# A change to a kernel

A Trainium2 kernel in Tile. Each change is traced through the code before it is run; then its result is given, and at the end why.

## The kernel

This version passes the check below. Parts that the changes do not touch are left out, as marked.

~~~python
import math
from contextlib import ExitStack
import numpy as np
import concourse.bass as bass
import concourse.tile as tile
from concourse import mybir
from concourse._compat import with_exitstack
from concourse.masks import make_block_diagonal, make_identity
F32 = mybir.dt.float32
BF16 = mybir.dt.bfloat16
AF = mybir.ActivationFunctionType
ALU = mybir.AluOpType
AX = mybir.AxisListType
PSUM = bass.MemoryType.PSUM
P = 128
T = 2048
NT = T // P
D = 512
NC = D // P
HEADS, HD = 16, 32
TB = 512
NTB = T // TB
# ... lines 23 to 25 left out
K2 = T // 8
# ... lines 27 to 31 left out
def two_layer_kernel(ctx: ExitStack, tc: tile.TileContext, a: dict, out: bass.AP):
    nc = tc.nc
    V, S, G, PE = nc.vector, nc.scalar, nc.gpsimd, nc.tensor
    cpool = ctx.enter_context(tc.tile_pool(name="consts", bufs=1))
    keep = ctx.enter_context(tc.tile_pool(name="keep", bufs=1))
    def const(shape, name, pool=cpool, dtype=F32):
        return pool.tile(shape, dtype, tag=name, name=name)
# ... lines 39 to 41 left out
    G.memset(eps5, 1e-5)
    eps_h = const([P, 1], "eps_h")
    G.memset(eps_h, HD * 1e-6)
    eps_d = const([P, 1], "eps_d")
    G.memset(eps_d, D * 1e-6)
    eps6 = const([P, 1], "eps6")
    G.memset(eps6, 1e-6)
    score = const([P, NT], "score", keep)
    mv2 = const([P, NT, 2], "mv2", keep)
    xn_d = tc.dram_tile([T, D], F32, name="xn_d")
    res_d = tc.dram_tile([T, D], F32, name="res_d")
    def load(eng, dst, src):
        eng.dma_start(out=dst, in_=src)
    def layernorm_stats(pool, dst, src, name):
        st = pool.tile([P, 6], F32, tag="bnst", name=name)
        V.bn_stats(out=st, in_=src)
        V.bn_aggr(out=dst, in_=st)
    def rsqrt_into(dst, var, eps, scale=1.0):
        S.activation(dst, var, AF.Sqrt, bias=eps, scale=scale)
        V.reciprocal(dst, dst)
    def normed(b, xr, pool):
        rs = pool.tile([P, 4], F32, tag="rs2", name=f"rs2_{b}")
        rsqrt_into(rs, mv2[:, 4 * b : 4 * b + 4, 1], eps5)
        for i in range(4):
            t = 4 * b + i
            xt, rows = xr[i], slice(t * P, (t + 1) * P)
            xn = pool.tile([P, D], F32, tag="xn2", name=f"xn2_{t}")
            V.tensor_scalar(xn, xt, mv2[:, t, 0:1], rs[:, i : i + 1], ALU.subtract, ALU.mult)
            load(nc.sync, xn_d[rows, :], xn)
            sj = pool.tile([P, D], F32, tag="sj", name=f"sj_{t}", bufs=1)
            V.scalar_tensor_tensor(
                sj, xn, 1.0, wr, ALU.mult, ALU.mult, accum_out=score[:, t : t + 1]
# ... lines 74 to 81 stand in the diff
    def vcopy(o, i):
        V.tensor_copy(o, i)
    def scopy(o, i):
        S.copy(o, i)
    wq_in = ExitStack()
    wq_pool = wq_in.enter_context(tc.tile_pool(name="wqp", bufs=1, side="right"))
    w_qk = const([P, NC, 2 * D], "w_qk", wq_pool)
    w_d = tc.dram_tile([E, T], F32, name="w_d")
    with ExitStack() as l0:
        xp = l0.enter_context(tc.tile_pool(name="xp", bufs=1, side="right"))
        w0 = l0.enter_context(tc.tile_pool(name="w0", bufs=1))
        def weight(name, shape, src, pool=w0):
            t = const(shape, name, pool)
            load(nc.sync, t, src)
# ... lines 96 to 99 left out
        with ExitStack() as p1:
            w1 = p1.enter_context(tc.tile_pool(name="w1", bufs=1))
            wk1 = p1.enter_context(tc.tile_pool(name="wk1", bufs=2))
            ps_kv = p1.enter_context(tc.tile_pool(name="ps_kv", bufs=1, space=PSUM))
            ps1 = p1.enter_context(tc.tile_pool(name="ps1", bufs=2, space=PSUM))
            kc = "(c p) o -> p c o"
            x = {}
            def load_x(t):
                x[t] = wk1.tile([P, D], F32, tag="x", name=f"x_{t}", bufs=8)
                load(nc.sync, x[t], a["x"][t * P : (t + 1) * P, :])
# ... lines 110 to 112 left out
            kb = weight("kb", [P, D], a["k_b"].partition_broadcast(P), w1)
# ... lines 114 to 121 left out
            make_block_diagonal(nc, bmask, HD)
            tie = const([P, E, E], "tie", w1)
            G.memset(tie, 1.0)
            G.affine_select(
                out=tie, in_=tie, pattern=[[1, E], [-1, E]], compare_op=ALU.is_gt, fill=0.0,
                base=0, channel_multiplier=0,
# ... lines 128 to 191 left out
                pk = ps1.tile([P, D], F32, tag="mm", name=f"pk_{t}")
# ... lines 193 to 196 left out
                pv = ps1.tile([P, D], F32, tag="mm", name=f"pv_{t}")
# ... lines 198 to 211 left out
                pg = ps1.tile([P, E], F32, tag="tr", name=f"pg_{t}")
# ... lines 213 to 222 left out
            for g in range(NC):
                V.tensor_tensor(bd[:, g, :], kv[g][:, 0:P], bmask, ALU.mult)
                ks = wk1.tile([P, 1], F32, tag="ks", name=f"ks_{g}")
# ... lines 226 to 234 left out
                wp = ps1.tile([E, TB], F32, tag="tr", name=f"wp_{q}")
# ... lines 236 to 242 left out
        with ExitStack() as p3:
            wk = p3.enter_context(tc.tile_pool(name="wk3", bufs=2, reuse_waits="tile"))
            ps_acc = p3.enter_context(
                tc.tile_pool(name="ps_acc", bufs=1, space=PSUM, reuse_waits="tile")
            )
            ps = p3.enter_context(tc.tile_pool(name="ps3", bufs=7, space=PSUM, reuse_waits="tile"))
            def mm(name):
                return ps.tile([P, TB], F32, tag="mm", name=name)
# ... lines 251 to 255 left out
            class Head:
# ... lines 257 to 284 left out
                def latent(self):
                    b = self.b
                    pl = mm(f"pl_{b}")
# ... lines 288 to 304 left out
                def steps(self):
                    last = self.projected(0)
# ... lines 307 to 309 left out
                    for g in range(1, NC):
# ... lines 311 to 313 left out
                        last = this
# ... lines 315 to 322 left out
            for b in range(NTB):
# ... lines 324 to 329 left out
                acc = ps_acc.tile([P, TB], F32, tag="acc", name=f"acc_{b}")
                for e in range(E):
# ... lines 332 to 336 left out
                    for j in range(2):
                        hb = slice(j * P, (j + 1) * P)
                        pg = mm(f"eg_{b}_{e}_{j}")
                        PE.matmul(pg, rwgT[:, e, hb], xl, start=True, stop=True)
                        pa = mm(f"ea_{b}_{e}_{j}")
                        PE.matmul(pa, rw1T[:, e, hb], xw, start=True, stop=True)
                        h = wk.tile([P, TB], F32, tag="h", name=f"h_{b}_{e}_{j}", bufs=3)
                        glu(pa, pg, h, f"e{b}_{e}_{j}")
                        PE.matmul(
                            acc, rw2T[:, j, e, :], h,
# ... lines 347 to 351 left out
                scopy(accT, acc)
                xr = []
                for i in range(TB // P):
                    t = b * (TB // P) + i
                    xr.append(wk.tile([P, D], F32, tag="xr", name=f"xr_{t}", bufs=4))
                    load(nc.sync, xr[i], res_d[t * P : (t + 1) * P, :])
                for i in range(TB // P):
                    t = b * (TB // P) + i
                    tok = slice(i * P, (i + 1) * P)
                    po = mm(f"po_{b}_{i}")
                    for g in range(NC):
                        PE.matmul(po, atT[:, g, tok], o_wT[:, g, :], start=g == 0, stop=False)
                    for j in range(2):
                        PE.matmul(po, sh[:, j, tok], sw2T[:, j, :], start=False, stop=False)
                    PE.matmul(po, accT[:, tok], WuT, start=False, stop=True)
                    V.tensor_tensor(xr[i], po, xr[i], ALU.add)
                    layernorm_stats(wk, mv2[:, t, :], xr[i], f"st2_{t}")
                normed(b, xr, wk)
    l1 = ctx.enter_context(tc.tile_pool(name="l1", bufs=1, reuse_waits="tile"))
    ident_b = const([P, P], "ident_b", l1, BF16)
    vcopy(ident_b, ident)
    mask = const([P, 3, P], "mask", l1)
    maskT = const([P, 2, P], "maskT", l1)
    mask_b = const([P, 3, P], "mask_b", l1, BF16)
    for m in (mask, maskT):
        G.memset(m, 0.0)
    for m, step, mult in (
        (mask[:, 0, :], 1, -1), (mask[:, 2, :], -1, 1), (maskT[:, 0, :], -1, 1), (maskT[:, 1, :], 1, -1)
    ):
        G.affine_select(
            out=m, in_=m, pattern=[[step, P]], compare_op=ALU.is_ge, fill=NEG, base=0,
            channel_multiplier=mult,
        )
    vcopy(mask_b, mask)
    ones_b = const([P, P], "ones_b", l1, BF16)
    G.memset(ones_b, 1.0)
    ones_f = const([P, HD], "ones_f", l1)
    G.memset(ones_f, 1.0)
    idx = const([P, 2], "idx", l1, mybir.dt.int32)
    gate = const([P, 2], "gate", l1)
# ... lines 392 to 397 stand in the diff
    negT = const([P, NC, T], "negT", qkv, BF16)
    parts = []
    for n in range(2):
# ... lines 401 to 407 stand in the diff
        mx = wk.tile([P, NC, 4, 3], F32, tag="mx", name=f"mx_{i}")
        for g in range(NC):
            lo = 0
            for c in range(nch):
                w = nb // nch + (c < nb % nch)
# ... lines 413 to 440 stand in the diff
        pn = parts[i % 2]
        vcopy(pn[:, :, :, 0], nm)
        V.tensor_tensor(pn[:, :, :, 1], nm, pn[:, :, :, 0], ALU.subtract)
        tn = ps_t.tile([P, NC, P], BF16, tag=ttag, name=f"tn_{i}")
        for g in range(NC):
            PE.transpose(tn[:, g, :], pn[:, g].rearrange("p h d -> p (h d)"), ident_b)
        scopy(negT[:, :, i * P : (i + 1) * P], tn)
    class Steps:
        def __init__(self, tiles, rate, **kw):
            self.tiles, self.kw = list(tiles), kw
            self.steps, self.now, self.rate, self.owed = iter(()), -1, rate, 0.0
            self.busy = False
        def some(self, below=NT):
            self.owed += self.rate
            while self.owed >= 1.0 - 1e-6:
                if not self.one(below):
                    self.owed = 0.0
                else:
                    self.owed -= 1.0
        def one(self, below=NT):
            while self.now < below:
                if next(self.steps, False) is not False:
                    return True
                self.busy = False
                if not self.tiles or self.tiles[0] >= below:
                    return False
                self.now, self.busy = self.tiles.pop(0), True
                self.steps = maxima(self.now, **self.kw)
            return False
        def left(self):
            return self.tiles or self.busy
        def upto(self, below):
            while self.one(below):
                pass
    def rows_of(j):
        return bass.IndirectOffsetOnAxis(ap=idx[:, j : j + 1], axis=0)
    def gather(dst, src, j):
        G.indirect_dma_start(out=dst, out_offset=None, in_=src[:, :], in_offset=rows_of(j))
    tight = dict(space=PSUM, reuse_waits="tile")
    with ExitStack() as p4:
        w4 = p4.enter_context(tc.tile_pool(name="w4", bufs=1, side="right", reuse_waits="tile"))
# ... lines 482 to 490 stand in the diff
            xnq[t] = xq.tile([P, D], F32, tag="xn", name=f"xnq_{t}")
            load(nc.sync, xnq[t], xn_d[t * P : (t + 1) * P, :])
        load_xn(0)
        load(nc.sync, w_v, a["w_qkv"][:, 2 * D : 3 * D].rearrange("(c p) o -> p c o", p=P))
        load_xn(1)
        cosg = const([P, NT, 2, HD], "cosg", w4)
        sing = const([P, NT, 2, HD], "sing", w4)
        gam = const([P, 2, 2, HD], "gam", w4)
        HH = HD // 2
        for tab, src in ((cosg, "cos1"), (sing, "sin1")):
            load(S, tab[:, :, 0, :], a[src])
        for j, n in enumerate(("q_gamma", "k_gamma")):
            load(S, gam[:, 0, j, :], a[n].partition_broadcast(P))
            load(S, gam[:, 1, j, 0:HH], a[n][HH:HD].partition_broadcast(P))
            load(S, gam[:, 1, j, HH:HD], a[n][0:HH].partition_broadcast(P))
        V.tensor_scalar_mul(gam[:, :, 1, :], gam[:, :, 1, :], math.sqrt(HD))
        for h, tab in enumerate((cosg, sing)):
            for j in (1, 0):
                G.tensor_tensor(
                    tab[:, :, j, :], tab[:, :, 0, :],
                    gam[:, h, j].unsqueeze(1).to_broadcast([P, NT, HD]), ALU.mult,
                )
        def turned(t):
            xn = xnq.pop(t)
            if t + 2 < NT:
                load_xn(t + 2)
            xnt = wk.tile([P, NC, P], F32, tag="xnt", name=f"xnt_{t}")
            transpose4(ps_t, lambda c: xn[:, c * P : (c + 1) * P], xnt, f"tr2_{t}", scopy)
            return xnt
        def normed_qk(t, pp):
            qk = wk.tile([P, 2, HEADS, HD], F32, tag="qk", name=f"qk_{t}")
            t1 = wk.tile([P, 2, HEADS, HD], F32, tag="t1", name=f"t1_{t}", bufs=1)
            rr = wk.tile([P, 2, HEADS], F32, tag="rr", name=f"rr_{t}")
            for j in range(2):
                S.activation(t1[:, j].rearrange("p h d -> p (h d)"), pp[j], AF.Square)
            V.tensor_reduce(rr, t1, AX.X, ALU.add)
            rsqrt_into(rr, rr, eps_h)
            for j in range(2):
                V.tensor_tensor(
                    qk[:, j], pp[j].rearrange("p (h d) -> p h d", d=HD),
                    rr[:, j].unsqueeze(2).to_broadcast([P, HEADS, HD]), ALU.mult,
                )
            V.tensor_tensor(
                t1, qk, cosg[:, t].unsqueeze(2).to_broadcast([P, 2, HEADS, HD]), ALU.mult
            )
            t2 = wk.tile([P, 2, HEADS, HD], F32, tag="t2", name=f"t2_{t}", bufs=1)
            for lo, s0 in ((0, HH), (HH, 0)):
                V.tensor_tensor(
                    t2[:, :, :, lo : lo + HH], qk[:, :, :, s0 : s0 + HH],
                    sing[:, t, :, lo : lo + HH].unsqueeze(2).to_broadcast([P, 2, HEADS, HH]),
                    ALU.mult,
# ... lines 542 to 554 stand in the diff
            G.affine_select(
                out=before, in_=before, pattern=[[-1, P]], compare_op=ALU.is_gt, fill=0.0,
                base=0, channel_multiplier=1,
            )
            after = const([P, P], "after", r5)
            G.memset(after, 1.0)
            G.affine_select(
                out=after, in_=after, pattern=[[1, P]], compare_op=ALU.is_gt, fill=0.0,
                base=0, channel_multiplier=-1,
# ... lines 564 to 572 stand in the diff
            vcopy(tokc[:, :, 1], score)
            srow = const([P, T], "srow", r5)
            for q in range(NT // 4):
                tp = ps_t.tile([P, 4 * P], F32, tag="tr", name=f"srow_{q}")
                for i in range(4):
                    t = 4 * q + i
                    PE.transpose(
                        tp[:, i * P : (i + 1) * P], score[:, t : t + 1].to_broadcast([P, P]), ident
                    )
                scopy(srow[:, q * 4 * P : (q + 1) * 4 * P], tp)
                yield
            cnt = const([P, NT, 3], "cnt", r5)
            G.memset(cnt, 0.0)
            for t in range(NT):
                own = score[:, t : t + 1]
                j1 = wk.tile([P, T], F32, tag="j1", name=f"j1_{t}", bufs=1)
                if t > 0:
                    V.tensor_scalar(
                        j1[:, 0 : t * P], srow[:, 0 : t * P], own, None, ALU.is_ge, ALU.add,
                        accum_out=cnt[:, t, 0:1],
                    )
                if t < NT - 1:
                    V.tensor_scalar(
                        j1[:, (t + 1) * P : T], srow[:, (t + 1) * P : T], own, None, ALU.is_gt,
                        ALU.add, accum_out=cnt[:, t, 1:2],
# ... lines 598 to 600 left out
                V.scalar_tensor_tensor(j2, mine, own, before, ALU.is_equal, ALU.mult)
                V.scalar_tensor_tensor(
                    j2, mine, own, j2, ALU.is_gt, ALU.add, accum_out=cnt[:, t, 2:3]
                )
                yield
            sel = const([P, NT], "sel", r5)
            V.tensor_reduce(sel, cnt, AX.X, ALU.add)
            V.tensor_scalar(sel, sel, K2 - 0.5, None, ALU.is_lt)
            inc = const([P, NT], "inc", r5)
            V.tensor_tensor_scan(inc, ones[:, 0:NT], sel, 0.0, ALU.mult, ALU.add)
            V.tensor_tensor(inc, inc, sel, ALU.subtract)
# ... lines 612 to 636 stand in the diff
            for j in range(3):
                pj = ps.tile([P, D], F32, tag="pj", name=f"p{j}_{t}")
                for c in range(NC):
# ... lines 640 to 671 stand in the diff
            return t
        lnw = const([P, 2, NC], "lnw", f5)
        delta = const([P, 2, D], "delta", f5)
        load(S, lnw[:, 0, :], a["ln1_w"])
        load(S, lnw[:, 1, :], a["ln2_w"])
        def rms_norm_T(src, which, name):
            hT = wk.tile([P, NC, K2], F32, tag="hT", name=f"hT_{name}", bufs=1)
            for j in range(2):
                ss = wk.tile([P, 1], F32, tag="ss", name=f"ss_{name}_{j}")
                h = wk.tile([P, D], F32, tag="hn", name=f"hn_{name}_{j}", bufs=1)
# ... lines 682 to 688 stand in the diff
                    hT[:, :, j * P : (j + 1) * P], tp,
                    lnw[:, which].unsqueeze(2).to_broadcast([P, NC, P]), ALU.mult,
                )
            return hT
        def project(hT, wt, j, bias, dst, name):
            pj = ps.tile([P, D], F32, tag="mm", name=name)
            for c in range(NC):
# ... lines 696 to 701 stand in the diff
        k2T = const([P, NKV2, K2], "k2T", f5)
        v2 = const([P, 2, NKV2 * HD2], "v2", f5)
        HH2 = HD2 // 2
        def rope_project(w_in, b_in, ch, dst, name):
            cs = slice(ch * D, (ch + 1) * D)
            wt = stream(w_in[:, cs], f"{name}w_{ch}")
            bt = wk.tile([P, D], F32, tag="bt", name=f"{name}b_{ch}")
            load(nc.sync, bt, b_in[cs].partition_broadcast(P))
            for j in range(2):
                qv = wk.tile([P, NHC, HD2], F32, tag="qv", name=f"{name}v_{ch}_{j}", bufs=1)
                project(hT, wt, j, bt, qv.rearrange("p h d -> p (h d)"), f"{name}p_{ch}_{j}")
                cos = rope2[:, j, 0:HH2].unsqueeze(1)
                sin = rope2[:, j, HH2:P].unsqueeze(1)
                r1 = wk.tile([P, NHC, HD2], F32, tag="r1", name=f"{name}r1_{ch}_{j}", bufs=1)
                r2 = wk.tile([P, NHC, HD2], F32, tag="r2", name=f"{name}r2_{ch}_{j}", bufs=1)
                half = [P, NHC, HH2]
                lo, hi = slice(0, HH2), slice(HH2, HD2)
                for s in (lo, hi):
                    V.tensor_tensor(r1[:, :, s], qv[:, :, s], cos.to_broadcast(half), ALU.mult)
                V.tensor_tensor(r2[:, :, lo], qv[:, :, hi], sin.to_broadcast(half), ALU.mult)
                V.tensor_tensor(r2[:, :, hi], qv[:, :, lo], sin.to_broadcast(half), ALU.mult)
# ... lines 723 to 730 stand in the diff
        for ch in range(NKV2 * HD2 // D):
            cs = slice(ch * D, (ch + 1) * D)
            wt = stream(a["wv"][:, cs], f"v2w_{ch}")
            bt = wk.tile([P, D], F32, tag="bt", name=f"v2b_{ch}")
            load(nc.sync, bt, a["bv"][cs].partition_broadcast(P))
            for j in range(2):
                project(hT, wt, j, bt, v2[:, j, cs], f"v2p_{ch}_{j}")
        oT = f5.tile([P, NH2, K2], F32, tag="big", name="oT")
        def queries(ch):
            q2T = wk.tile([P, NHC, K2], F32, tag="q2T", name=f"q2T_{ch}")
            rope_project(a["wq"], a["bq"], ch, q2T, "q2")
            return q2T
        def attend(ch, q2T):
            rep = NH2 // NKV2
# ... lines 745 to 756 stand in the diff
                    pr[:, :, :n], pS[:, :, :n], 1.0 / math.sqrt(HD2),
                    mask[:, 2 - j : 3, :].rearrange("p b k -> p (b k)").unsqueeze(1)
                    .to_broadcast([P, NHC, n]), ALU.mult, ALU.add,
                )
                V.tensor_reduce(mx[:, 0, :], pr[:, :, :n], AX.X, ALU.max, negate=True)
                for hl in range(NHC):
                    S.activation(
                        pr[:, hl, :n], pr[:, hl, :n], AF.Exp, bias=mx[:, 0, hl : hl + 1],
                        accum_out=mx[:, 1, hl : hl + 1],
                    )
                V.reciprocal(mx[:, 1, :], mx[:, 1, :])
                V.tensor_tensor(
                    pr[:, :, :n], pr[:, :, :n],
                    mx[:, 1, :].unsqueeze(2).to_broadcast([P, NHC, n]), ALU.mult,
                )
                pT = []
# ... lines 773 to 780 stand in the diff
                    kvh = (ch * NHC + h0) // rep
                    for b in range(j + 1):
                        PE.matmul(
                            po[:, h0 : h0 + rep, :].rearrange("p h q -> p (h q)"),
                            v2[:, b, kvh * HD2 : (kvh + 1) * HD2],
# ... lines 786 to 791 stand in the diff
            q2T = queries(ch)
            if waiting is not None:
                attend(*waiting)
            waiting = (ch, q2T)
        attend(*waiting)
        pa = [ps.tile([P, D], F32, tag="mm", name=f"pao_{j}") for j in range(2)]
        for ch in range(NH2 // NC):
            wt = stream(a["wo"][ch * D : (ch + 1) * D, :], f"wo_{ch}")
            for i in range(NC):
                h = ch * NC + i
                for j in range(2):
                    PE.matmul(
# ... lines 804 to 809 stand in the diff
        hT = rms_norm_T(xs, 1, "b")
        NFC = INTER // D
        act = f5.tile([P, INTER // P, K2], F32, tag="big", name="act")
        for ch in range(NFC):
            cs = slice(ch * D, (ch + 1) * D)
            wg = stream(a["w_gate"][:, cs], f"wg_{ch}")
            wu = stream(a["w_up"][:, cs], f"wu_{ch}")
            for i in range(NC):
                fs = slice(i * P, (i + 1) * P)
# ... lines 819 to 827 stand in the diff
        pm = [ps.tile([P, D], F32, tag="mm", name=f"pm_{j}") for j in range(2)]
        for ch in range(NFC):
            wd = stream(a["w_down"][ch * D : (ch + 1) * D, :], f"wd_{ch}")
            for i in range(NC):
                f = ch * NC + i
                for j in range(2):
                    PE.matmul(
# ... lines 835 to 840 stand in the diff
            G.indirect_dma_start(
                out=res_d[:, :], out_offset=rows_of(j), in_=delta[:, j, :], in_offset=None,
                compute_op=ALU.add,
            )
    wo_pool = ctx.enter_context(tc.tile_pool(name="wo_pool", bufs=1, reuse_waits="tile"))
    w_out = const([P, NC, D], "w_out", wo_pool)
    load(S, w_out, a["w_out"].rearrange("(c p) o -> p c o", p=P))
    v = const([P, NT, D], "v", wo_pool)
    for t in range(NT):
        load(nc.sync, v[:, t, :], v_d[t * P : (t + 1) * P, :])
    pt = ctx.enter_context(tc.tile_pool(name="pt", bufs=6, reuse_waits="tile"))
    acc_pool = ctx.enter_context(tc.tile_pool(name="acc_pool", bufs=2, reuse_waits="tile"))
    wk = ctx.enter_context(tc.tile_pool(name="wk7", bufs=2, reuse_waits="tile"))
    ps_s = ctx.enter_context(tc.tile_pool(name="ps_s", bufs=3, **tight))
    ps_v = ctx.enter_context(tc.tile_pool(name="ps_v7", bufs=1, **tight))
    QT = 4
    def units(Q):
        one = [
            (kb, max(QT * Q, kb), min(QT * Q + QT - 1, kb + NWB - 1))
            for kb in range(max(0, QT * Q - NWB + 1), QT * Q + QT)
        ]
        whole = [[u] for u in one if u[2] - u[1] == QT - 1]
        part = [u for u in one if u[2] - u[1] < QT - 1]
        tails = [u for u in part if u[1] == QT * Q]
        heads = {u[1]: u for u in part if u[1] > QT * Q}
# ... lines 866 to 889 stand in the diff
        causal = unit[-1][1] == unit[-1][0]
        spots = []
        if edge and causal and len(unit) == 2:
            spots = [(unit[0][2], 0, 2)]
# ... lines 894 to 913 stand in the diff
        load(nc.sync, res, res_d[rows, :])
        po = ps_s.tile([P, D], F32, tag="s", name=f"po_{i}")
        for g in range(NC):
            PE.matmul(
                po, aT[:, g, j0 : j0 + P], w_out[:, g, :], start=g == 0, stop=g == NC - 1
            )
        o = wk.tile([P, D], F32, tag="o", name=f"o_{i}")
        V.tensor_tensor(o, po, res, ALU.add)
        load(nc.sync, out[rows, :], o)
    class Group:
        def __init__(self, Q, g, aT):
            self.Q, self.g, self.aT, self.us = Q, g, aT, units(Q)
            self.av = self.sm = None
            self.acc = []
        def summed(self, n):
            if (self.Q, self.g) == (NT // QT - 1, NC - 1):
                return n >= len(self.us) - 2
            return n % 3 == 2 and self.Q > 0
        def values(self, n, got):
            Q, g, unit = self.Q, self.g, self.us[n]
            if n == 0:
                self.av = ps_v.tile([P, QT * P], F32, tag="av", name=f"av_{Q}_{g}")
            q0, o = unit[0][1] * P, QT * Q * P
            for kb, t0, t1 in unit:
                for h in range(4):
                    hs = slice((4 * g + h) * HD, (4 * g + h + 1) * HD)
                    PE.matmul(
                        self.av[h * HD : (h + 1) * HD, t0 * P - o : (t1 + 1) * P - o],
                        v[:, kb, hs], got[h // 2][:, h % 2, t0 * P - q0 : (t1 + 1) * P - q0],
                        start=n == 0, stop=n == len(self.us) - 1 and kb == unit[-1][0],
                        skip_group_check=True,
                    )
            if n == len(self.us) - 1:
                scopy(self.aT[:, g, :], self.av)
        def sums(self, got, q0, q1, last):
            first = self.sm is None
            if first:
                self.sm = ps_v.tile([P, QT * P], F32, tag="sm", name=f"sm_{self.Q}_{self.g}")
            for h in range(4):
                PE.matmul(
                    self.sm[h * HD : (h + 1) * HD, q0:q1], ones_f,
                    got[h // 2][:, h % 2, : q1 - q0], start=first, stop=last,
                    skip_group_check=True,
                )
        def gathered(self, n, got):
            unit, o = self.us[n], QT * self.Q * P
            q0, q1 = unit[0][1] * P - o, (unit[-1][2] + 1) * P - o
            if n == 0:
                self.acc = got
# ... lines 963 to 969 stand in the diff
            Q, g, aT = self.Q, self.g, self.aT
            yield
            self.sums(self.acc, 0, QT * P, True)
            rec = wk.tile([P, QT * P], F32, tag="rec", name=f"rec_{Q}_{g}")
            scopy(rec, self.sm)
            for j in range(QT):
                js = slice(j * P, (j + 1) * P)
                V.reciprocal(rec[:, js], rec[:, js])
                V.tensor_tensor(aT[:, g, js], aT[:, g, js], rec[:, js], ALU.mult)
# ... lines 979 to 1001 stand in the diff
                            pass
                        ending = pending[0].ending()
                next(ending, None)
                pending = (group, n, got)
    group.values(*pending[1:])
    group.gathered(*pending[1:])
    for _ in ending:
        pass
    for _ in group.ending():
# ... lines 1011 to 1015 left out
def _layouts(inputs):
    g = {k: np.asarray(w) for k, w in inputs.items()}
    a0, f0, a1, f1 = "L0_attn_", "L0_ffn_", "L1_attn_", "L1_ffn_"
    d = {"x": g[a0 + "hidden_states"].reshape(T, D)}
    for n in "qkvo":
        d[n + "_wT"] = g[f"{a0}{n}_w"].T
        d[n + "_b"] = g[f"{a0}{n}_b"]
    d["q_b"] = d["q_b"].reshape(NC, P).T
    d["sw1T"], d["swgT"], d["sw2T"] = (g[f0 + n].T for n in ("sw1", "swg", "sw2"))
    d["rw1T"], d["rwgT"], d["rw2T"] = (g[f0 + n].transpose(2, 0, 1) for n in ("rw1", "rwg", "rw2"))
    d["WgT"], d["WdT"], d["WuT"] = (g[f0 + n].T for n in ("Wg", "Wdown", "Wup"))
# ... lines 1027 to 1031 left out
    for n in ("ln1_w", "ln2_w"):
        d[n] = g[f1 + n].reshape(NC, P).T
    cos, sin = _rope(T, HD)
    d["cos1"] = np.concatenate([cos, cos], 1)
    d["sin1"] = np.concatenate([-sin, sin], 1)
    d["rope2"] = np.concatenate(_rope(T, HD2), 1)
    for n in ("cos1", "sin1"):
        d[n] = d[n].reshape(NT, P, HD).transpose(1, 0, 2)
    return {k: np.ascontiguousarray(w) for k, w in d.items()}
def kernel(**inputs):
# ... lines 1042 to 1050 left out
    out = nc.dram_tensor("out_0", (T, D), F32, kind="ExternalOutput").ap()
# ... lines 1052 to 1055 left out
~~~

## The check

Each version is built for the chip and then run in the instruction-level simulator with its race detector on. The run must end, and the outputs must be finite and agree with the reference within bounds. A version can fail by a data race, a semaphore race, a deadlock, NaN or inf, wrong values, a read of memory that it has not written, or a refusal by the build. The simulator fills memory that was never written with NaN and refuses most reads of bytes that still belong to an earlier tile. Tile gives a tile its slot at its first write; tiles of one tag take their slots in the order in which the code first writes them, while other ready work may be reordered; a deadlock over slots is found when the kernel is built.

## Change 1, to the kernel above

~~~diff
--- before.py
+++ after.py
@@ -74,8 +74,8 @@
             )
             G.tensor_tensor(xt, xt, xn, ALU.add)
             load(nc.sync, res_d[rows, :], xt)
-    def transpose4(pool, src_of, dst, name, copy):
-        tp = pool.tile([P, NC, P], F32, tag="tr", name=name)
+    def transpose4(pool, src_of, dst, name, copy, tag="tr"):
+        tp = pool.tile([P, NC, P], F32, tag=tag, name=name)
         for c in range(NC):
             PE.transpose(tp[:, c, :], src_of(c), ident)
         copy(dst, tp)
@@ -392,6 +392,7 @@
     xs = const([P, 2, D], "xs", l1)
     rope2 = const([P, 2, P], "rope2", l1)
     v_d = tc.dram_tile([T, D], F32, name="v_d")
+    list_d = tc.dram_tile([K2 + T, 2], F32, name="list_d")
     qkv = ctx.enter_context(tc.tile_pool(name="qkv", bufs=1, reuse_waits="tile"))
     qT = const([P, NC, T], "qT", qkv)
     kT = const([P, NC, T], "kT", qkv)
@@ -401,7 +402,7 @@
         pn = const([P, NC, 4, HD], f"parts{n}", l1, BF16)
         G.memset(pn, 0.0)
         parts.append(pn)
-    def maxima(i, wk, ps_a, tag, ps_t, ttag):
+    def maxima(i, wk, ps_a, ps_t, ttag):
         nb = min(i + 1, NWB)
         kb0 = i + 1 - nb
         nch = -(-nb // 4)
@@ -413,28 +414,23 @@
                 ks = slice((kb0 + lo) * P, (kb0 + lo + w) * P)
                 edge = nb == NWB and c == 0
                 last = c == nch - 1
-                for hp in (1, 0):
-                    pS = ps_a.tile([P, 2, 4 * P], F32, tag=tag, name=f"pa_{i}_{g}_{c}_{hp}")
-                    for hh in range(2):
-                        r = slice((2 * hp + hh) * HD, (2 * hp + hh + 1) * HD)
+                pS = ps_a.tile([P, 4, 4 * P], F32, tag="a", name=f"pa_{i}_{g}_{c}")
+                for h in range(4):
+                    r = slice(h * HD, (h + 1) * HD)
+                    PE.matmul(
+                        pS[:, h, : w * P], qT[r, g, i * P : (i + 1) * P], kT[r, g, ks],
+                        start=True, stop=not (edge or last),
+                    )
+                for h in range(4):
+                    if edge:
+                        PE.matmul(pS[:, h, 0:P], ident_b, mask_b[:, 0, :], start=False, stop=True)
+                    if last:
                         PE.matmul(
-                            pS[:, hh, : w * P], qT[r, g, i * P : (i + 1) * P],
-                            kT[r, g, ks], start=True, stop=not (edge or last),
+                            pS[:, h, (w - 1) * P : w * P], ident_b, mask_b[:, 2, :],
+                            start=False, stop=True,
                         )
-                    for hh in range(2):
-                        if edge:
-                            PE.matmul(
-                                pS[:, hh, 0:P], ident_b, mask_b[:, 0, :], start=False, stop=True
-                            )
-                        if last:
-                            PE.matmul(
-                                pS[:, hh, (w - 1) * P : w * P], ident_b, mask_b[:, 2, :],
-                                start=False, stop=True,
-                            )
-                    V.tensor_reduce(
-                        mx[:, g, 2 * hp : 2 * hp + 2, c], pS[:, :, : w * P], AX.X, ALU.max
-                    )
-                    yield
+                V.tensor_reduce(mx[:, g, :, c], pS[:, :, : w * P], AX.X, ALU.max)
+                yield
                 lo += w
         nm = wk.tile([P, NC, 4], F32, tag="nm", name=f"nm_{i}")
         V.tensor_reduce(nm, mx[:, :, :, :nch], AX.X, ALU.max, negate=True)
@@ -482,9 +478,9 @@
         xq = p4.enter_context(tc.tile_pool(name="xq", bufs=3, side="right", reuse_waits="tile"))
         r5 = p4.enter_context(tc.tile_pool(name="r5", bufs=1, side="right", reuse_waits="tile"))
         wk = p4.enter_context(tc.tile_pool(name="wk4", bufs=2, side="right", reuse_waits="tile"))
-        ps_t = p4.enter_context(tc.tile_pool(name="ps_t4", bufs=2, **tight))
-        ps = p4.enter_context(tc.tile_pool(name="ps4", bufs=4, **tight))
-        ps_r = p4.enter_context(tc.tile_pool(name="ps_r", bufs=1, **tight))
+        ps_a = p4.enter_context(tc.tile_pool(name="ps_a4", bufs=1, **tight))
+        ps = p4.enter_context(tc.tile_pool(name="ps4", bufs=3, **tight))
+        ps_t = p4.enter_context(tc.tile_pool(name="ps_t4", bufs=1, **tight))
         w_v = const([P, NC, D], "w_v", w4)
         xnq = {}
         def load_xn(t):
@@ -542,13 +538,12 @@
                 )
             V.tensor_tensor(qk, t1, t2, ALU.add)
             return qk
-        def turned_qk(t, qk):
-            for j, (dst, cp) in enumerate(((qT, scopy), (kT, vcopy))):
-                transpose4(
-                    ps_t,
-                    lambda g: qk[:, j, 4 * g : 4 * g + 4, :].rearrange("p h d -> p (h d)"),
-                    dst[:, :, t * P : (t + 1) * P], f"trqk_{t}_{j}", cp,
-                )
+        def turned_qk(t, qk, j):
+            dst, cp = ((qT, scopy), (kT, vcopy))[j]
+            transpose4(
+                ps_t, lambda g: qk[:, j, 4 * g : 4 * g + 4, :].rearrange("p h d -> p (h d)"),
+                dst[:, :, t * P : (t + 1) * P], f"trqk_{t}_{j}", cp,
+            )
         def routing():
             before = const([P, P], "before", r5)
             G.memset(before, 1.0)
@@ -564,9 +559,6 @@
             )
             ones = const([P, P], "ones", r5)
             G.memset(ones, 1.0)
-            places = const([P, K2], "places", r5)
-            G.iota(places, pattern=[[1, K2]], base=0, channel_multiplier=0,
-                   allow_small_or_imprecise_dtypes=True)
             tokc = const([P, NT, 2], "tokc", r5)
             G.iota(tokc[:, :, 0], pattern=[[P, NT]], base=0, channel_multiplier=1,
                    allow_small_or_imprecise_dtypes=True)
@@ -612,25 +604,30 @@
             pl = ps_t.tile([P, NT], F32, tag="tr", name="pplace")
             PE.matmul(pl, after, sel, start=True, stop=False)
             PE.matmul(pl, ones, inc, start=False, stop=True)
-            pos = const([P, NT], "pos", r5)
-            V.scalar_tensor_tensor(pos, pl, 1.0, sel, ALU.add, ALU.mult)
-            V.tensor_scalar_add(pos, pos, -1.0)
+            pos = const([P, NT, 3], "pos", r5)
+            V.tensor_scalar_add(pos[:, :, 1], tokc[:, :, 0], float(K2))
+            V.tensor_tensor(pos[:, :, 2], pl, pos[:, :, 1], ALU.subtract)
+            V.tensor_tensor(pos[:, :, 2], pos[:, :, 2], sel, ALU.mult)
+            V.tensor_tensor(pos[:, :, 0], pos[:, :, 2], pos[:, :, 1], ALU.add)
+            place = const([P, NT], "place", r5, mybir.dt.int32)
+            vcopy(place, pos[:, :, 0])
             yield
+            for t in range(NT):
+                G.indirect_dma_start(
+                    out=list_d[:, :],
+                    out_offset=bass.IndirectOffsetOnAxis(ap=place[:, t : t + 1], axis=0),
+                    in_=tokc[:, t, :], in_offset=None,
+                )
+            st = const([P, 2, 2], "st", r5)
+            load(nc.sync, st, list_d[0:K2, :].rearrange("(j p) c -> p j c", p=P))
+            vcopy(idx, st[:, :, 0])
+            S.activation(gate, st[:, :, 1], AF.Sigmoid)
             for j in range(2):
-                pi = ps_t.tile([P, 2], F32, tag="tr", name=f"pi{j}")
-                for t in range(NT):
-                    hot = wk.tile([P, P], F32, tag="hot", name=f"hot_{j}_{t}")
-                    V.tensor_scalar(
-                        hot, places[:, j * P : (j + 1) * P], pos[:, t : t + 1], None, ALU.is_equal
-                    )
-                    PE.matmul(pi, hot, tokc[:, t, :], start=t == 0, stop=t == NT - 1)
-                st = wk.tile([P, 2], F32, tag="st", name=f"gst_{j}")
-                vcopy(st, pi)
-                vcopy(idx[:, j : j + 1], st[:, 0:1])
-                S.activation(gate[:, j : j + 1], st[:, 1:2], AF.Sigmoid)
-                yield
+                gather(xs[:, j, :], xn_d, j)
+                gather(rope2[:, j, :], a["rope2"], j)
+            yield
         route = routing()
-        early = Steps(range(NT // 2 + 1), 2.6, wk=wk, ps_a=ps_r, tag="row", ps_t=ps_t, ttag="tr")
+        early = Steps(range(NT // 2), 1.1, wk=wk, ps_a=ps_a, ps_t=ps_t, ttag="tr")
         xnt, last_qk = turned(0), None
         for t in range(NT):
             pp = []
@@ -640,32 +637,30 @@
                     w = w_v[:, c, :] if j == 2 else w_qk[:, c, j * D : (j + 1) * D]
                     PE.matmul(pj, xnt[:, c, :], w, start=c == 0, stop=c == NC - 1)
                 pp.append(pj)
-                if j == 0 and last_qk is not None:
-                    turned_qk(t - 1, last_qk)
-                early.some(min(t, NT // 2 + 1))
+                if j < 2 and last_qk is not None:
+                    turned_qk(t - 1, last_qk, j)
+                if j == 2 and t < NT - 1:
+                    xnt = turned(t + 1)
+                early.some(min(t, NT // 2))
             vt = wk.tile([P, D], F32, tag="vt", name=f"vt_{t}")
             scopy(vt, pp[2])
             load(nc.sync, v_d[t * P : (t + 1) * P, :], vt)
-            if t < NT - 1:
-                xnt = turned(t + 1)
             last_qk = normed_qk(t, pp)
             next(route, None)
             next(route, None)
-        turned_qk(NT - 1, last_qk)
-        early.upto(NT // 2 + 1)
+        for j in range(2):
+            turned_qk(NT - 1, last_qk, j)
+        early.upto(NT // 2)
         for _ in route:
             pass
-        for j in range(2):
-            gather(xs[:, j, :], xn_d, j)
-            gather(rope2[:, j, :], a["rope2"], j)
     wq_in.close()
     with ExitStack() as p5:
         f5 = p5.enter_context(tc.tile_pool(name="f5", bufs=1, side="right", reuse_waits="tile"))
         fw = p5.enter_context(tc.tile_pool(name="fw", bufs=5, side="right", reuse_waits="tile"))
         wk = p5.enter_context(tc.tile_pool(name="wk6", bufs=2, side="right", reuse_waits="tile"))
+        ps_a = p5.enter_context(tc.tile_pool(name="ps_a6", bufs=1, **tight))
         ps = p5.enter_context(tc.tile_pool(name="ps6", bufs=4, **tight))
-        ps_s = p5.enter_context(tc.tile_pool(name="ps_s6", bufs=1, **tight))
-        ps_t = p5.enter_context(tc.tile_pool(name="ps_t6", bufs=2, **tight))
+        late = Steps(range(NT // 2, NT), 0.9, wk=wk, ps_a=ps_a, ps_t=ps, ttag="mm")
         def stream(src, name):
             t = fw.tile([P, NC, D], F32, tag="fw", name=name)
             load(nc.sync, t, src.rearrange("(c p) o -> p c o", p=P))
@@ -682,7 +677,7 @@
                 S.activation(h, src[:, j, :], AF.Square, accum_out=ss)
                 rsqrt_into(ss, ss, eps_d)
                 V.tensor_scalar(h, src[:, j, :], ss, math.sqrt(D), ALU.mult, ALU.mult)
-                tp = ps_t.tile([P, NC, P], F32, tag="tr", name=f"trh_{name}_{j}")
+                tp = ps.tile([P, NC, P], F32, tag="mm", name=f"trh_{name}_{j}")
                 for c in range(NC):
                     PE.transpose(tp[:, c, :], h[:, c * P : (c + 1) * P], ident)
                 V.tensor_tensor(
@@ -696,6 +691,8 @@
                 PE.matmul(
                     pj, hT[:, c, j * P : (j + 1) * P], wt[:, c, :], start=c == 0, stop=c == NC - 1
                 )
+                if c % 2:
+                    late.some()
             V.tensor_tensor(dst, pj, bias, ALU.add)
         hT = rms_norm_T(xs, 0, "a")
         NHC = D // HD2
@@ -723,8 +720,8 @@
                 V.tensor_tensor(r1[:, :, lo], r1[:, :, lo], r2[:, :, lo], ALU.subtract)
                 V.tensor_tensor(r1[:, :, hi], r1[:, :, hi], r2[:, :, hi], ALU.add)
                 transpose4(
-                    ps_t, lambda c: r1[:, c, :], dst[:, :, j * P : (j + 1) * P],
-                    f"{name}t_{ch}_{j}", scopy,
+                    ps, lambda c: r1[:, c, :], dst[:, :, j * P : (j + 1) * P],
+                    f"{name}t_{ch}_{j}", scopy, tag="mm",
                 )
         for ch in range(NKV2 // NHC):
             rope_project(a["wk"], a["bk"], ch, k2T[:, ch * NHC : (ch + 1) * NHC, :], "k2")
@@ -745,12 +742,13 @@
             for j in range(2):
                 n = (j + 1) * P
                 nm = f"{ch}_{j}"
-                pS = ps_s.tile([P, NHC, K2], F32, tag="s", name=f"s2_{nm}")
+                pS = ps_a.tile([P, NHC, 4 * P], F32, tag="a", name=f"s2_{nm}")
                 for hl in range(NHC):
                     PE.matmul(
                         pS[:, hl, :n], q2T[:, hl, j * P : (j + 1) * P], k2T[:, (ch * NHC + hl) // rep, 0:n],
                         start=True, stop=True,
                     )
+                late.some()
                 pr = wk.tile([P, NHC, K2], F32, tag="pr", name=f"pr_{nm}")
                 mx = wk.tile([P, 2, NHC], F32, tag="mx2", name=f"mx2_{nm}")
                 V.scalar_tensor_tensor(
@@ -773,8 +771,8 @@
                 for b in range(j + 1):
                     pT.append(wk.tile([P, NHC, P], F32, tag="pT", name=f"pT_{nm}_{b}"))
                     transpose4(
-                        ps_t, lambda c: pr[:, c, b * P : (b + 1) * P], pT[b], f"trp_{nm}_{b}",
-                        scopy,
+                        ps, lambda c: pr[:, c, b * P : (b + 1) * P], pT[b], f"trp_{nm}_{b}",
+                        scopy, tag="mm",
                     )
                 po = ps.tile([P, NHC, P], F32, tag="mm", name=f"o2_{nm}")
                 for h0 in range(0, NHC, rep):
@@ -786,6 +784,7 @@
                             pT[b][:, h0 : h0 + rep, :].rearrange("p h q -> p (h q)"),
                             start=b == 0, stop=b == j,
                         )
+                late.some()
                 vcopy(oT[:, ch * NHC : (ch + 1) * NHC, j * P : (j + 1) * P], po)
         waiting = None
         for ch in range(NH2 // NHC):
@@ -804,6 +803,7 @@
                         pa[j], oT[:, h, j * P : (j + 1) * P], wt[:, i, :],
                         start=h == 0, stop=h == NH2 - 1,
                     )
+                late.some()
         for j in range(2):
             scopy(delta[:, j, :], pa[j])
             V.tensor_tensor(xs[:, j, :], xs[:, j, :], delta[:, j, :], ALU.add)
@@ -819,9 +819,11 @@
                 pg = ps.tile([P, K2], F32, tag="mm", name=f"mg_{ch}_{i}")
                 for c in range(NC):
                     PE.matmul(pg, wg[:, c, fs], hT[:, c, :], start=c == 0, stop=c == NC - 1)
+                late.some()
                 pu = ps.tile([P, K2], F32, tag="mm", name=f"mu_{ch}_{i}")
                 for c in range(NC):
                     PE.matmul(pu, wu[:, c, fs], hT[:, c, :], start=c == 0, stop=c == NC - 1)
+                late.some()
                 sg = wk.tile([P, K2], F32, tag="sg", name=f"sg_{ch}_{i}")
                 S.activation(sg, pg, AF.Silu)
                 V.tensor_tensor(act[:, ch * NC + i, :], pu, sg, ALU.mult)
@@ -835,6 +837,8 @@
                         pm[j], act[:, f, j * P : (j + 1) * P], wd[:, i, :],
                         start=f == 0, stop=f == INTER // P - 1,
                     )
+                late.some()
+        late.upto(NT)
         for j in range(2):
             V.tensor_tensor(delta[:, j, :], pm[j], delta[:, j, :], ALU.add)
             V.tensor_scalar_mul(delta[:, j, :], delta[:, j, :], gate[:, j : j + 1])
@@ -866,24 +870,24 @@
         both = [[u, heads.pop(u[2] + 1)] for u in tails]
         whole.sort(key=lambda u: u[0][0] != QT * Q)
         return whole + both + [[u] for u in heads.values()]
-    def probabilities(g, unit, hp, name, base):
+    def probabilities(g, unit, name, base):
         q0, q1 = unit[0][1] * P, (unit[-1][2] + 1) * P
         n = q1 - q0
-        pS = ps_s.tile([P, 2, QT * P], F32, tag="s", name=f"ps_{name}_{hp}")
-        for hh in range(2):
-            r = slice((2 * hp + hh) * HD, (2 * hp + hh + 1) * HD)
-            for m, (kb, t0, t1) in enumerate(unit):
+        pS = [
+            ps_s.tile([P, 2, QT * P], F32, tag="s", name=f"ps_{name}_{hp}") for hp in range(2)
+        ]
+        for m, (kb, t0, t1) in enumerate(unit):
+            for h in range(4):
+                r = slice(h * HD, (h + 1) * HD)
                 PE.matmul(
-                    pS[:, hh, t0 * P - q0 : (t1 + 1) * P - q0], kT[r, g, kb * P : (kb + 1) * P],
-                    qT[r, g, t0 * P : (t1 + 1) * P], start=m == 0, stop=False,
-                    skip_group_check=True,
-                )
-        late.some()
-        for hh in range(2):
-            h = 2 * hp + hh
+                    pS[h // 2][:, h % 2, t0 * P - q0 : (t1 + 1) * P - q0],
+                    kT[r, g, kb * P : (kb + 1) * P], qT[r, g, t0 * P : (t1 + 1) * P],
+                    start=m == 0, stop=False, skip_group_check=True,
+                )
+        for h in range(4):
             r = slice(h * HD, h * HD + 2)
             PE.matmul(
-                pS[:, hh, :n], ones_b[r, :], negT[r, g, q0:q1], start=False, stop=True,
+                pS[h // 2][:, h % 2, :n], ones_b[r, :], negT[r, g, q0:q1], start=False, stop=True,
                 skip_group_check=True,
             )
         edge = unit[0][2] == unit[0][0] + NWB - 1
@@ -894,20 +898,23 @@
         else:
             spots += [(unit[0][2], 0, 1)] if edge else []
             spots += [(unit[-1][1], 1, 2)] if causal else []
-        for tile_, m0, m1 in spots:
-            s = slice(tile_ * P - q0, tile_ * P - q0 + (m1 - m0) * P)
-            w = (m1 - m0) * P
-            V.tensor_tensor(
-                pS[:, :, s], pS[:, :, s],
-                maskT[:, m0:m1, :].rearrange("p m k -> p (m k)").unsqueeze(1)
-                .to_broadcast([P, 2, w]), ALU.add,
-            )
-        if base:
-            pT = acc_pool.tile([P, 2, QT * P], F32, tag=f"acc{hp}", name=f"acc_{name}_{hp}")
-        else:
-            pT = pt.tile([P, 2, QT * P], F32, tag="pt", name=f"pt_{name}_{hp}")
-        S.activation(pT[:, :, :n], pS[:, :, :n], AF.Exp)
-        return pT
+        got = []
+        for hp in range(2):
+            for tile_, m0, m1 in spots:
+                s = slice(tile_ * P - q0, tile_ * P - q0 + (m1 - m0) * P)
+                w = (m1 - m0) * P
+                V.tensor_tensor(
+                    pS[hp][:, :, s], pS[hp][:, :, s],
+                    maskT[:, m0:m1, :].rearrange("p m k -> p (m k)").unsqueeze(1)
+                    .to_broadcast([P, 2, w]), ALU.add,
+                )
+            if base:
+                pT = acc_pool.tile([P, 2, QT * P], F32, tag=f"acc{hp}", name=f"acc_{name}_{hp}")
+            else:
+                pT = pt.tile([P, 2, QT * P], F32, tag="pt", name=f"pt_{name}_{hp}")
+            S.activation(pT[:, :, :n], pS[hp][:, :, :n], AF.Exp)
+            got.append(pT)
+        return got
     def output(i, aT, j0):
         rows = slice(i * P, (i + 1) * P)
         res = wk.tile([P, D], F32, tag="res", name=f"res_{i}")
@@ -963,7 +970,7 @@
             elif self.summed(n):
                 self.sums(got, q0, q1, False)
             else:
-                for hp, eng in enumerate((G, V if n % 3 == 0 or self.Q == NT // QT - 1 else G)):
+                for hp, eng in enumerate((G, V)):
                     part = self.acc[hp][:, :, q0:q1]
                     eng.tensor_tensor(part, part, got[hp][:, :, : q1 - q0], ALU.add)
         def ending(self):
@@ -979,23 +986,16 @@
                 yield
                 if g == NC - 1:
                     output(QT * Q + j, aT, j * P)
-    late = Steps(
-        range(NT // 2 + 1, NT), 1.0, wk=wk, ps_a=ps_s, tag="s", ps_t=ps_s, ttag="s"
-    )
     pending, ending = None, iter(())
     for Q in range(NT // QT):
-        if Q >= 2:
-            late.upto(QT * Q + QT)
         aT = wk.tile([P, NC, QT * P], F32, tag="aT", name=f"aT_{Q}")
         for g in range(NC):
             group = Group(Q, g, aT)
             for n, unit in enumerate(group.us):
                 name = f"{Q}_{g}_{n}"
-                got = [probabilities(g, unit, 0, name, n == 0)]
+                got = probabilities(g, unit, name, n == 0)
                 if pending is not None:
                     pending[0].values(*pending[1:])
-                got.append(probabilities(g, unit, 1, name, n == 0))
-                if pending is not None:
                     pending[0].gathered(*pending[1:])
                     if pending[1] == len(pending[0].us) - 1:
                         for _ in ending:
~~~

### Trace

1. Hunks in order.
- `transpose4` gains a `tag` argument.
- New DRAM tile `list_d` [K2+T, 2] = [2304, 2].
- `maxima`: one `pS` [P,4,512] fp32, tag "a", four heads, one reduce and one yield per chunk.
- p4 PSUM pools: `ps_a4` bufs 1, `ps4` bufs 3, `ps_t4` bufs 1.
- `turned_qk` takes `j`; `places` removed.
- Routing: `pos` [P,NT,3], `place` int32, 16 indirect scatters into `list_d`, read-back into `st`, `idx`, `gate`; the gathers move into the generator.
- `early` covers tiles 0..7; `turned(t+1)` moves into the `j == 2` trip.
- p5 pools: `ps_a6` bufs 1, `ps6` bufs 4; `late` covers tiles 8..15, with `tn` on tag "mm".
- p5 transposes move to "mm"; the `pS` of `attend` moves to `ps_a`, tag "a"; `late.some()` is added in `project`, `attend`, the wo loop and the MLP loops; `late.upto(NT)` follows.
- `probabilities` handles both `hp` in one call; the `gathered` engines become (G, V); the old `late` is removed.

2. PSUM banks. `pS` is 4×512×4 B = 8 KiB, 4 banks. p4: 4 + 3 ("pj") + 1 ("tr", at most 2 KiB) = 8. p5: tag "a" is 4 banks with NHC = 4 (`transpose4` walks `r1[:, c, :]` for c < NC), "mm" is 4 × 1 bank, total 8. Final phase: 3×2 + "av" + "sm" = 8. All three fit.

3. Row tiles in `maxima`. Head h reads partitions 32h..32h+31 and writes `pS[:, h, :]` at byte 2048h, its own bank. The mask matmuls follow with `start=False` on columns already written. In `probabilities`, head h goes to `pS[h // 2][:, h % 2]`, again one bank per head, and `start=m == 0` opens each bank once. No two heads' row tiles share a bank.

4. p4 slots. The single "tr" slot is filled by transposes (for `pl` by matmuls) and drained by a copy issued directly after (for `pl` by a `V.tensor_tensor` soon after), so each `tp`, `tn`, `srow` tile and `pl` has its reader issued before the next tile's first write. "pj" has 3 slots for `pp[0..2]`; tile t+1's first writes come after `scopy(vt, pp[2])` and `normed_qk(t, pp)`. `xnt = turned(t + 1)` is rebound after the j = 2 matmuls, the last readers of the old `xnt`, and "xnt" has 2 slots. In `maxima` the `tensor_reduce` stands before `yield`, so no "a" tile from `maxima` is left open across a step.

5. Does `early` read `kT` before it is written? Trip t, j = 0 writes `qT` tile t−1 only; `kT` tile t−1 comes at j = 1. `early.some(min(t, 8))` at j = 0 has `below = t`, and `one` starts a tile when `self.tiles[0] < below`, so tile t−1 is admitted. At t = 0, `below = 0`: `now = -1 < 0`, the empty iterator gives False, `tiles[0] = 0 >= 0` returns False, and `owed` resets to 0. At t = 1, j = 0: `turned_qk(0, last_qk, 0)` writes `qT[:, :, 0:128]`. `owed = 1.1`, `one(1)` pops tile 0, loops as 0 < 1, and runs `maxima(0)`: nb = 1, g = 0, `ks = slice(0, 128)`, the matmul reads `kT[r, 0, 0:128]`. In the old code both j were turned before this call. Now `turned_qk(0, last_qk, 1)` is issued only in the next trip, and no earlier printed line writes `kT`. So the read precedes the first write of `kT` in program order. Tile orders the later `vcopy` behind this read, so on every schedule the matmul reads `kT` bytes never written under that name. The bytes of pool `qkv` are either fresh or still those of a layer-0 tile.

6. Scatter indices. With `sel = 1`, `pos0 = pl`; with `sel = 0`, `pos0 = K2 + token`, in 256..2303, inside 2304 rows. `pl` counts selected tokens on one side by partition and tile, giving distinct values 0..255, as 256 tokens have rank below `K2 - 0.5`. The Trainium skill page "DMA: Bandwidth & Descriptors" requires unique destinations within one scatter, which holds here. Rows 0..255 are all written before `load(nc.sync, st, list_d[0:K2, :]...)`; the out access pattern is `list_d[:, :]`, so the read-back depends on every scatter. `V.tensor_tensor(pos[:, :, 2], pl, ...)` has one PSUM input. The gathers follow `vcopy(idx, ...)`.

7. The single "a" slot in `attend`. The order is: `pS = ps_a.tile(..., tag="a", name=f"s2_{nm}")`, four matmuls, `late.some()`, then `V.scalar_tensor_tensor(pr, pS, ...)`, the reader. If `late.some()` steps, `maxima` writes a new "a" tile, `pa_...`, which needs the one slot that `s2` holds. `s2` is released once the `scalar_tensor_tensor` completes. Its inputs are `s2`, `mask`, and a "pr" slot, none of which depends on the `pa` tile. Tile assigns slots at first write and may reorder other ready work, so that reader can be scheduled ahead of the `pa` matmuls and their reduce. The "pr" slot (2 bufs) is freed by transposes of an earlier j that precede `s2` in the code. No cycle is forced by data; whether `late` still has steps at that point depends on NWB and NH2, whose lines are left out. With rate 0.9 and tiles 8..15 at up to 12 steps each, steps remain likely. A deadlock here needs the scheduler to keep issue order, which the printed lines do not show.

8. "mm" pressure in p5. During the wo loop `pa[0]` and `pa[1]` hold 2 of 4 slots; `tn` takes a third and `scopy(negT...)` frees it. In the MLP, `pg`, `pu` and `tn` make 3. In `attend`, `po` is open across `late.some()`, plus `tn`: 2. Four slots are never exceeded.

9. Data for `late`. `qT` and `kT` are complete after p4's final `turned_qk` loop. `late.upto(NT)` finishes `negT` tiles 8..15 before the final phase, and `early.upto(8)` finishes 0..7: at `now = 7 < 8` the generator runs to its end, including the `negT` copy.

10. Final phase. Two `pS` tiles plus one `po` fit 3 "s" slots; `po` is drained at once. "pt" holds pending 2 + current 2 of 6. The mask add and `Exp` on a bank are ordered through the same tile.

11. Weighing. The "a" slot of step 7 could give a build-time deadlock only if the reader cannot move ahead, and its inputs allow it to move. The read in step 5 is certain on every schedule: `maxima(0)` at t = 1, j = 0 reads `kT[r, 0, 0:128]` before `turned_qk(0, last_qk, 1)` writes it. The expected first failure is a read of unwritten or foreign memory.

Verdict before the run: it reads memory that it has not written, or goes out of bounds (chance of passing: 3 in 100).

### Result

The version read memory that it had not written, or went out of bounds.

~~~text
RuntimeError: Attempt to read data for sbuf tensor kT_3449 (id: 670) accessed memory that's potentially conflicting with
  - rwgT_200 (line 38, id: 57)
~~~

## Trying a fix

Step 5 found this fault. The message's `kT_3449` is the `kT` whose columns `maxima(0)` reads at t = 1, j = 0, before `turned_qk(0, last_qk, 1)`; `rwgT_200` is the layer-0 tile that last held those bytes. The j = 0 call must admit one tile fewer.

~~~diff
--- before.py
+++ after.py
@@ -642,5 +642,5 @@
                 if j == 2 and t < NT - 1:
                     xnt = turned(t + 1)
-                early.some(min(t, NT // 2))
+                early.some(min(t - (j == 0), NT // 2))
             vt = wk.tile([P, D], F32, tag="vt", name=f"vt_{t}")
             scopy(vt, pp[2])
~~~

At j = 0 only tiles up to t - 2 are admitted, whose `qT` and `kT` are both written; from j = 1 on, tile t - 1 is complete. At t = 0 the bound -1 makes `one` return False at once. A generator begun in trip t - 1 is at most at tile t - 2, so it is not cut off. `early.upto(NT // 2)` still finishes the rest. The remaining risk is the single "a" slot in `attend`, though the run reached a read error rather than a slot deadlock. Chance of passing: 83 in 100.

The patched version passed the check.

The run confirms that the new bound at `j == 0` closes the read and that the rest of the change passes with it; the patched version was not run on a chip. The patch cures the fault: it withholds only a tile whose `kT` columns are not yet written. It gives up starting tile t−1 at j = 0, so `early.upto(NT // 2)` may have more steps left. The printed lines show no other place to mend.

## Why change 1 failed

The deciding rule comes from the code and the check: a read that the simulator checks, such as this matmul's of `kT`, must follow, in code order, the write of those bytes under that tile's name. Before the change the interleaved call already admitted tile t−1 at j = 0, through `min(t, NT // 2 + 1)`, but `turned_qk(t - 1, last_qk)` stood ahead of it and wrote both tensors.

A chip could be harmed too: by the code's order the row maxima of tile 0, group 0, come from stale bytes, and they feed `negT` (not run).

The trace in hindsight. Step 5 decided it, and its expected failure is the one that came.

The result settles that the bytes were `rwgT`'s, not fresh. It also settles step 7: the build found no slot deadlock, and the patched version keeps `late.some()` between the `s2` matmuls and their reader. No run shows whether `late` has steps left there.

Step 7 guessed at reordering and took "up to 12 steps each" from NC = 4 and the three chunk columns of `mx`; the true count depends on NWB, which is not printed. Step 2 inferred NHC = 4 from `transpose4`, as HD2 is not printed. Step 6 assumed a dependency through `list_d[:, :]`; the patched version keeps those lines.

To carry over. When a producer that wrote two tiles in one call is split across loop trips, recheck the bound that admits an interleaved consumer. Run the first admitted step by hand and confirm that every tile it reads, here `kT` as well as `qT`, is written earlier in the code.
